# A change to a kernel

A Trainium2 kernel in Tile for eight cores. Each change is traced through the code before it is run; then its result is given, and at the end why.

## The inputs

From the reference program:

~~~python
kernel_name = 'mk_recurrent_d1_jaxref_r8_3e0b0f'
~~~

The reference program's inputs, by name, type and shape, before any split over the cores:

~~~text
L0_attn_x: bfloat16 [8, 512, 128]
L0_attn_Wq: bfloat16 [128, 128]
L0_attn_Wk: bfloat16 [128, 128]
L0_attn_Wv: bfloat16 [128, 128]
L0_attn_Wo: bfloat16 [128, 128]
L0_attn_compressibility: bfloat16 [16, 1, 1]
L0_attn_phase_threshold: bfloat16 [16, 1, 1]
L0_ffn_norm1_w: bfloat16 [128]
L0_ffn_norm2_w: bfloat16 [128]
L0_ffn_wq: bfloat16 [128, 128]
L0_ffn_wk: bfloat16 [128, 128]
L0_ffn_wv: bfloat16 [128, 128]
L0_ffn_wo: bfloat16 [128, 128]
L0_ffn_router_w: bfloat16 [128, 8]
L0_ffn_sh_gate: bfloat16 [128, 256]
L0_ffn_sh_up: bfloat16 [128, 256]
L0_ffn_sh_down: bfloat16 [256, 128]
L0_ffn_e_gate: bfloat16 [8, 128, 256]
L0_ffn_e_up: bfloat16 [8, 128, 256]
L0_ffn_e_down: bfloat16 [8, 256, 128]
~~~

## The kernel

This version passes the check below. Lines that stand in the diff are not repeated here, as marked.

~~~python
import numpy as np
import ml_dtypes
import concourse.bass as bass
import concourse.tile as tile
from concourse import mybir
F32 = mybir.dt.float32
BF = mybir.dt.bfloat16
F16 = mybir.dt.float16
AF = mybir.ActivationFunctionType
OP = mybir.AluOpType
AX = mybir.AxisListType
RSQ8 = 8.0**-0.5
def input_shard_spec():
    return {"L0_attn_x": (("core_a", "core_b", "hbm"), None, None)}
# ... lines 15 to 23 stand in the diff
    selA = np.zeros((16, 4, 128), np.float32)
    for g in range(2):
        for pp in range(128):
            i, b, r = pp // 32, (pp % 32) // 16, pp % 16
            h = 4 * i + 2 * g + b
            if r < 8:
                selA[h, 2 * g, pp] = 1.0
            elif r == 8:
                selA[h, 2 * g + 1, pp] = 1.0
    f32 = np.concatenate([maskB, maskA, oneA, iota, ident], axis=1).astype(np.float32)
# ... lines 34 to 40 stand in the diff
    nc = tc.nc
    out = outs[0]
    cf_np, sA_np, cb_np, sE_np = _consts()
    cf_d = nc.inline_tensor(cf_np, name="consts_f")
    sA_d = nc.inline_tensor(sA_np, name="consts_sa")
    cb_d = nc.inline_tensor(cb_np, name="consts_b")
    sE_d = nc.inline_tensor(sE_np, name="consts_se")
    I = {k[3:]: v[tuple(slice(None) for _ in v.shape)] for k, v in ins.items()}
# ... lines 49 to 61 stand in the diff
        nc.scalar.dma_start(out=cb[:], in_=cb_d[:, :])
        wA = sb("wA", [128, 4, 128], BF)
        small = sb("small", [128, 4], BF)
        nc.scalar.dma_start(out=small[0:16, 2:3], in_=I["attn_compressibility"].rearrange("h a b -> h (a b)"))
        nc.sync.dma_start(out=wA[:, 0, :], in_=I["attn_Wq"][:, :])
        nc.scalar.dma_start(out=small[0:16, 3:4], in_=I["attn_phase_threshold"].rearrange("h a b -> h (a b)"))
        nc.sync.dma_start(out=wA[:, 1, :], in_=I["attn_Wk"][:, :])
        nc.scalar.preload_act_table_set("natural_log_exp_and_others")
        selA = sb("selA", [16, 512])
        nc.sync.dma_start(out=selA[:], in_=sA_d[:, :])
        cf = sb("cf", cf_np.shape)
        nc.sync.dma_start(out=cf[:], in_=cf_d[:, :])
        wB = sb("wB", [128, 4, 128], BF)
        nc.gpsimd.dma_start(out=wA[:, 2, :], in_=I["attn_Wv"][:, :])
        nc.gpsimd.dma_start(out=wB[:, 0, :], in_=I["ffn_wq"][:, :])
        nc.sync.dma_start(out=wB[:, 1, :], in_=I["ffn_wk"][:, :])
        nc.sync.dma_start(out=small[:, 0:1], in_=I["ffn_norm1_w"].unsqueeze(1))
        nc.sync.dma_start(out=wB[:, 2, :], in_=I["ffn_wv"][:, :])
        nc.sync.dma_start(out=wA[:, 3, :], in_=I["attn_Wo"][:, :])
        nc.sync.dma_start(out=wB[:, 3, :], in_=I["ffn_wo"][:, :])
        nc.sync.dma_start(out=small[:, 1:2], in_=I["ffn_norm2_w"].unsqueeze(1))
        rw = sb("rw", [128, 8], BF)
        nc.sync.dma_start(out=rw[:], in_=I["ffn_router_w"][:, :])
        selE = sb("selE", [8, 1024], BF)
        nc.sync.dma_start(out=selE[:], in_=sE_d[:, :])
        gw = sb("gw", [128, 9, 256], BF)
        uw = sb("uw", [128, 9, 256], BF)
        dw = sb("dw", [128, 9, 2, 128], BF)
        nc.sync.dma_start(out=gw[:, 8, :], in_=I["ffn_sh_gate"][:, :])
        nc.sync.dma_start(out=uw[:, 8, :], in_=I["ffn_sh_up"][:, :])
        nc.sync.dma_start(out=dw[:, 8], in_=I["ffn_sh_down"].rearrange("(f p) d -> p f d", p=128))
        for h in range(2):
            es = slice(4 * h, 4 * h + 4)
            nc.sync.dma_start(out=gw[:, es, :], in_=I["ffn_e_gate"][es].rearrange("e d f -> d e f"))
            nc.sync.dma_start(out=uw[:, es, :], in_=I["ffn_e_up"][es].rearrange("e d f -> d e f"))
            nc.sync.dma_start(
# ... lines 98 to 107 stand in the diff
        nc.gpsimd.memset(wqA[:].bitcast(F32), 0.0)
        nc.gpsimd.memset(wkA[:].bitcast(F32), 0.0)
        vA = sb("vA", [128, 16, 2, 96], BF)
        vB = sb("vB", [128, 16, 2, 96], F16)
        for v in (vA, vB):
            nc.gpsimd.memset(v[:, :, :, 16:48].bitcast(F32), 0.0)
            for mh in range(2):
                nc.gpsimd.memset(v[:, :, mh, :].rearrange("p a (m c) -> p a m c", c=48)[:, :, :, 8:16], 1.0)
        st = sb("st", [128, 4, 6])
        mv = sb("mv", [128, 4, 2])
        for t in range(4):
            nc.vector.bn_stats(st[:, t, :], x[:, t, :])
        for t in range(4):
            nc.vector.bn_aggr(mv[:, t, :], st[:, t, :])
        vv = sb("vv", [128, 2, 4])
        nc.vector.tensor_scalar(vv[:, 0, :], mv[:, :, 1], 1e-5, None, op0=OP.add)
        nc.vector.tensor_scalar(vv[:, 1, :], mv[:, :, 1], 1.0 + 1e-6, 1e-11, op0=OP.mult, op1=OP.add)
        lv = sb("lv", [128, 2, 4])
        nc.scalar.activation(lv[:], vv[:], AF.Ln)
        rr = sb("rr", [128, 2, 4])
        nc.scalar.activation(rr[:], lv[:], AF.Exp, scale=-0.5)
        rA, rB = rr[:, 0, :], rr[:, 1, :]
        xn = sb("xn", [128, 4, 128], BF)
        hn = sb("hn", [128, 4, 128])
        xn32 = sb("xn32", [128, 4, 128])
        for t in range(4):
            nc.vector.tensor_scalar(xn[:, t, :], x[:, t, :], mv[:, t, 0:1], rA[:, t : t + 1], op0=OP.subtract, op1=OP.mult)
        sv = sb("sv", [16, 8])
        nc.scalar.activation(sv[:, 0:1], small[0:16, 2:3], AF.Abs)
        nc.scalar.activation(sv[:, 1:2], sv[:, 0:1], AF.Exp, scale=-1.0)
        nc.scalar.activation(sv[:, 2:3], sv[:, 1:2], AF.Ln, bias=1.0)
        nc.vector.tensor_scalar(sv[:, 3:4], small[0:16, 2:3], 0.0, 1e-6, op0=OP.max, op1=OP.add)
        nc.vector.tensor_tensor(sv[:, 4:5], sv[:, 2:3], sv[:, 3:4], op=OP.add)
# ... lines 141 to 453 stand in the diff
                    for f in range(2):
                        nc.tensor.matmul(pu[:, 256 * f : 256 * f + 256], lhsT=uw[:, e, 128 * f : 128 * f + 128], rhs=src, start=True, stop=True)
                    sg = wrk.tile([128, 512], BF, tag="sg", name="sg", bufs=4)
# ... lines 457 to 471 stand in the diff
~~~

## The check

Each version is built for the chip and then run in the instruction-level simulator with its race detector on. The run must end, and the outputs must be finite and agree with the reference within bounds. A version can fail by a data race, a semaphore race, a deadlock, NaN or inf, wrong values, a read of memory that it has not written, or a refusal by the build. The simulator fills memory that was never written with NaN and refuses most reads of bytes that still belong to an earlier tile. Tile gives a tile its slot at its first write; tiles of one tag take their slots in the order in which the code first writes them, while other ready work may be reordered; a deadlock over slots is found when the kernel is built. The race detector takes semaphore waits and drains, with what follows from them, as order. Queue order serves between TensorE's matmuls and transposes, except in the row-tile case below; on another engine it does not order a compute instruction's write after an earlier compute instruction's read, whatever the distance. It also counts as data races, when nothing orders them, two engines on one PSUM bank and 32-partition quadrant, reads included; two matmuls from different row tiles of one tiling mode into one bank and quadrant; and two Pool instructions in which different Q7 cores both read or both write the same 16 partitions, the cores being counted from each operand's start partition. A wait on an engine's compute instruction covers its earlier compute instructions. Most reads of SBUF or PSUM bytes last written under another tensor's name are refused, padding included.

## Change 1, to the kernel above

~~~diff
--- before.py
+++ after.py
@@ -15,9 +15,9 @@
 def _consts():
     p = np.arange(128)
     ident = np.eye(128, dtype=np.float32)
-    negmask = -(p[:, None] <= p[None, :]).astype(np.float32)
+    causal = (p[:, None] <= p[None, :]).astype(np.float32)
     rep = (p % 32) // 8
-    maskB = np.stack([rep % 2, rep // 2], axis=1).astype(np.float32)
+    maskB = np.stack([rep == 2, rep == 1, np.where(p % 32 // 2 == 12, -1.0, 0.0)], axis=1).astype(np.float32)
     maskA = (((p[:, None] % 32) // 16 == np.arange(2)[None, :]) & (p[:, None] % 16 < 8)).astype(np.float32)
     oneA = (((p[:, None] % 32) // 16 == np.arange(2)[None, :]) & (p[:, None] % 16 == 8)).astype(np.float32)
     iota = np.tile(np.arange(8, dtype=np.float32)[None, :], (128, 1))
@@ -34,7 +34,7 @@
     selE = np.zeros((8, 8, 128), np.float32)
     for e in range(8):
         selE[e, e, :] = 1.0
-    bf = np.concatenate([ident, negmask, negmask], axis=1)
+    bf = np.concatenate([ident, causal, causal], axis=1)
     b16 = ml_dtypes.bfloat16
     return f32, selA.reshape(16, 512), bf.astype(b16), selE.reshape(8, 1024).astype(b16)
 def kernel(tc, ins, outs):
@@ -49,13 +49,15 @@
     with (
         tc.sbuf_pool(name="cst", bufs=1) as cst,
         tc.sbuf_pool(name="wrk", bufs=2) as wrk,
-        tc.psum_pool(name="pss", bufs=2) as pss,
-        tc.psum_pool(name="psw", bufs=4) as psw,
+        tc.psum_pool(name="pss", bufs=3) as pss,
+        tc.psum_pool(name="psa", bufs=1) as psa,
     ):
         def sb(name, shape, dt=F32):
             return cst.tile(list(shape), dt, name=name)
-        def pw(shape=(128, 512), dt=F32):
-            return psw.tile(list(shape), dt, tag="w", name="w")
+        def ps2(dt=F32):
+            return pss.tile([128, 2, 512 if dt == F32 else 1024], dt, tag="s", name="s")
+        def bankof(tag, shape=(128, 512), dt=F32):
+            return psa.tile(list(shape), dt, tag=tag, name=tag)
         x = sb("x", [128, 4, 128], BF)
         nc.sync.dma_start(out=x[:], in_=I["attn_x"][0].rearrange("(p t) d -> p t d", t=4))
         cb = sb("cb", cb_np.shape, BF)
@@ -98,10 +100,10 @@
                 out=dw[:, es].rearrange("p e f d -> p (e f) d"),
                 in_=I["ffn_e_down"][es].rearrange("e (f p) d -> p (e f) d", p=128),
             )
-        maskB, maskA, oneA, iota = cf[:, 0:2], cf[:, 2:4], cf[:, 4:6], cf[:, 6:14]
-        identf = cf[:, 14:142]
-        identb, negmask = cb[:, 0:128], cb[:, 128:384]
-        mhalf = sb("mhalf", [128, 4])
+        maskB, oneB, maskA, oneA, iota = cf[:, 0:2], cf[:, 2:3], cf[:, 3:5], cf[:, 5:7], cf[:, 7:15]
+        identf = cf[:, 15:143]
+        identb, causal = cb[:, 0:128], cb[:, 128:384]
+        mhalf = sb("mhalf", [128, 2])
         nc.gpsimd.memset(mhalf[:], -0.5)
         wqA = sb("wqA", [128, 2, 128], BF)
         wkA = sb("wkA", [128, 2, 128], BF)
@@ -141,313 +143,341 @@
         nc.vector.reciprocal(sv[:, 5:6], sv[:, 4:5])
         nc.vector.tensor_scalar(sv[:, 6:7], sv[:, 5:6], RSQ8, None, op0=OP.mult)
         nc.vector.scalar_tensor_tensor(sv[:, 7:8], small[0:16, 3:4], -1.0, sv[:, 5:6], op0=OP.mult, op1=OP.mult)
-        ptw = pw((128, 512), BF)
+        ptw = ps2(BF)
         for n in range(2):
-            nc.tensor.transpose(ptw[:, 128 * n : 128 * n + 128], wA[:, n, :], identb)
+            nc.tensor.transpose(ptw[:, 0, 128 * n : 128 * n + 128], wA[:, n, :], identb)
         for n, dst in enumerate((wqA, wkA)):
-            src = ptw[:, 128 * n : 128 * n + 128].rearrange("p (i g c) -> p g i c", i=4, g=2)
+            src = ptw[:, 0, 128 * n : 128 * n + 128].rearrange("p (i g c) -> p g i c", i=4, g=2)
             for g in range(2):
                 d = dst[:, g, :].rearrange("p (c s) -> p c s", s=16)[:, :, 0:8]
                 nc.scalar.activation(d, src[:, g].rearrange("p i (b d) -> p i b d", b=2), AF.Copy)
-        psc = pw((128, 4))
+        pxt = ps2(BF)
+        for t in range(4):
+            nc.tensor.transpose(pxt[:, 0, 128 * t : 128 * t + 128], xn[:, t, :], identb)
+        xT = sb("xT", [128, 512], BF)
+        nc.scalar.activation(xT[:].rearrange("c (p t) -> c t p", t=4), pxt[:, 0, 0:512].rearrange("c (t p) -> c t p", t=4), AF.Copy)
+        psc = ps2()
         for g in range(2):
-            nc.tensor.matmul(psc[:, 2 * g : 2 * g + 1], lhsT=selA[:, 256 * g : 256 * g + 128], rhs=sv[:, 6:7], start=True, stop=True)
-            nc.tensor.matmul(psc[:, 2 * g + 1 : 2 * g + 2], lhsT=selA[:, 256 * g + 128 : 256 * g + 256], rhs=sv[:, 7:8], start=True, stop=True)
+            nc.tensor.matmul(psc[:, 0, 2 * g : 2 * g + 1], lhsT=selA[:, 256 * g : 256 * g + 128], rhs=sv[:, 6:7], start=True, stop=True)
+            nc.tensor.matmul(psc[:, 0, 2 * g + 1 : 2 * g + 2], lhsT=selA[:, 256 * g + 128 : 256 * g + 256], rhs=sv[:, 7:8], start=True, stop=True)
         sbA = sb("sbA", [128, 4])
-        nc.vector.tensor_copy(sbA[:], psc[:])
+        nc.vector.tensor_copy(sbA[:], psc[:, 0, 0:4])
         nrm = sb("nrm", [128, 2])
         nc.gpsimd.tensor_copy(nrm[:, 0:1], small[:, 0:1])
-        pxt = pw((128, 512), BF)
         for t in range(4):
-            nc.tensor.transpose(pxt[:, 128 * t : 128 * t + 128], xn[:, t, :], identb)
-        xT = sb("xT", [128, 512], BF)
-        nc.scalar.activation(xT[:].rearrange("c (p t) -> c t p", t=4), pxt[:].rearrange("c (t p) -> c t p", t=4), AF.Copy)
-        for t in range(4):
-            nc.vector.tensor_scalar(hn[:, t, :], x[:, t, :], mv[:, t, 0:1], rB[:, t : t + 1], op0=OP.subtract, op1=OP.mult)
+            nc.gpsimd.tensor_scalar(hn[:, t, :], x[:, t, :], mv[:, t, 0:1], rB[:, t : t + 1], op0=OP.subtract, op1=OP.mult)
         qA = sb("qA", [128, 2, 512], BF)
         kA = sb("kA", [128, 4, 512], BF)
         def projA(g):
-            pq = pw()
-            nc.tensor.matmul(pq[:], lhsT=wqA[:, g, :], rhs=xT[:], start=True, stop=True)
-            nc.vector.tensor_scalar(qA[:, g, :], pq[:], sbA[:, 2 * g : 2 * g + 1], sbA[:, 2 * g + 1 : 2 * g + 2], op0=OP.mult, op1=OP.add)
-            pk = pw()
-            nc.tensor.matmul(pk[:], lhsT=wkA[:, g, :], rhs=xT[:], start=True, stop=True)
+            pq = ps2()
+            nc.tensor.matmul(pq[:, 0, :], lhsT=wqA[:, g, :], rhs=xT[:], start=True, stop=True)
+            nc.tensor.matmul(pq[:, 1, :], lhsT=wkA[:, g, :], rhs=xT[:], start=True, stop=True)
+            nc.vector.tensor_scalar(qA[:, g, :], pq[:, 0, :], sbA[:, 2 * g : 2 * g + 1], sbA[:, 2 * g + 1 : 2 * g + 2], op0=OP.mult, op1=OP.add)
             for b in range(2):
                 if b == 0 and g == 0:
-                    nc.scalar.activation(kA[:, 2 * g + b, :], pk[:], AF.Identity, bias=oneA[:, b : b + 1], scale=maskA[:, b : b + 1])
+                    nc.scalar.activation(kA[:, 2 * g + b, :], pq[:, 1, :], AF.Identity, bias=oneA[:, b : b + 1], scale=maskA[:, b : b + 1])
                 else:
-                    nc.vector.tensor_scalar(kA[:, 2 * g + b, :], pk[:], maskA[:, b : b + 1], oneA[:, b : b + 1], op0=OP.mult, op1=OP.add)
-        projA(0)
+                    nc.vector.tensor_scalar(kA[:, 2 * g + b, :], pq[:, 1, :], maskA[:, b : b + 1], oneA[:, b : b + 1], op0=OP.mult, op1=OP.add)
         wvo = sb("wvo", [128, 2, 128], BF)
-        for n in range(2):
-            ptv = pw((128, 128), BF)
-            nc.tensor.transpose(ptv[:], wA[:, 2 + n, :], identb)
-            nc.vector.tensor_copy(wvo[:, n, :], ptv[:])
-        pht = pw()
-        for t in range(4):
-            nc.tensor.transpose(pht[:, 128 * t : 128 * t + 128], hn[:, t, :], identf)
         hT = sb("hT", [128, 512], BF)
         hL = sb("hL", [128, 512], BF)
-        nc.vector.tensor_scalar(hT[:], pht[:], nrm[:, 0:1], None, op0=OP.mult)
-        nc.vector.scalar_tensor_tensor(hL[:], pht[:], nrm[:, 0:1], hT[:], op0=OP.mult, op1=OP.subtract)
         wrep = sb("wrep", [128, 2, 4, 4, 4, 8], BF)
-        for m in range(4):
+        nc.gpsimd.memset(wrep[:].rearrange("p n m i r d -> p (n m i) r d")[:, :, 3, :], 0.0)
+        qkB = sb("qkB", [128, 2, 4, 512], BF)
+        def wv_prep():
+            ptv = ps2(BF)
             for n in range(2):
+                nc.tensor.transpose(ptv[:, 0, 128 * n : 128 * n + 128], wA[:, 2 + n, :], identb)
+            nc.vector.tensor_copy(wvo[:].rearrange("p n c -> p (n c)"), ptv[:, 0, 0:256])
+        def h_prep():
+            pht = ps2()
+            for t in range(4):
+                nc.tensor.transpose(pht[:, 0, 128 * t : 128 * t + 128], hn[:, t, :], identf)
+            nc.vector.tensor_scalar(hT[:], pht[:, 0, :], nrm[:, 0:1], None, op0=OP.mult)
+            nc.vector.scalar_tensor_tensor(hL[:], pht[:, 0, :], nrm[:, 0:1], hT[:], op0=OP.mult, op1=OP.subtract)
+        def wrep_prep(n):
+            for m in range(4):
                 src = wB[:, n, :].rearrange("p (i m d) -> p m i d", i=4, m=4)[:, m]
-                nc.gpsimd.tensor_copy(wrep[:, n, m], src.unsqueeze(2).broadcast_to([128, 4, 4, 8]))
+                nc.gpsimd.tensor_copy(wrep[:, n, m, :, 0:3, :], src.unsqueeze(2).broadcast_to([128, 4, 3, 8]))
         def vproj(dst, parts, w):
-            pv = pw()
+            pv = ps2()
             for t in range(4):
                 for n, lhs in enumerate(parts):
-                    nc.tensor.matmul(pv[:, 128 * t : 128 * t + 128], lhsT=lhs[:, 128 * t : 128 * t + 128], rhs=w, start=n == 0, stop=n == len(parts) - 1)
-            src = pv[:].rearrange("p (a h m c) -> p a h m c", a=16, h=2, m=2)
+                    nc.tensor.matmul(pv[:, 0, 128 * t : 128 * t + 128], lhsT=lhs[:, 128 * t : 128 * t + 128], rhs=w, start=n == 0, stop=n == len(parts) - 1)
+            src = pv[:, 0, :].rearrange("p (a h m c) -> p a h m c", a=16, h=2, m=2)
             for mh in range(2):
                 d = dst[:, :, mh, :].rearrange("p a (m c) -> p a m c", c=48)[:, :, :, 0:8]
                 nc.vector.tensor_copy(d, src[:, :, mh])
-        qkB = sb("qkB", [128, 2, 4, 512], BF)
-        def projB(n, m):
-            pq = pw()
-            w = wrep[:, n, m].rearrange("p i r d -> p (i r d)")
-            nc.tensor.matmul(pq[:], lhsT=w, rhs=hT[:], start=True, stop=False)
-            nc.tensor.matmul(pq[:], lhsT=w, rhs=hL[:], start=False, stop=True)
-            hm = wrk.tile([128, 512], BF, tag="hm", name="hm", bufs=3)
-            nc.vector.tensor_scalar(hm[:], pq[:], maskB[:, n : n + 1], None, op0=OP.mult)
-            nc.vector.tensor_tensor(qkB[:, n, m, :], pq[:], hm[:], op=OP.subtract)
+        def projB(m):
+            pq = ps2()
+            for n in range(2):
+                w = wrep[:, n, m].rearrange("p i r d -> p (i r d)")
+                nc.tensor.matmul(pq[:, n, :], lhsT=w, rhs=hT[:], start=True, stop=False)
+                nc.tensor.matmul(pq[:, n, :], lhsT=w, rhs=hL[:], start=False, stop=True)
+            hm = wrk.tile([128, 2, 512], BF, tag="hm", name="hm", bufs=2)
+            nc.vector.tensor_scalar(hm[:, 0, :], pq[:, 0, :], maskB[:, 0:1], None, op0=OP.mult)
+            nc.vector.tensor_scalar(hm[:, 1, :], pq[:, 1, :], maskB[:, 1:2], oneB, op0=OP.mult, op1=OP.add)
+            nc.vector.tensor_tensor(qkB[:, :, m, :], pq[:], hm[:], op=OP.subtract)
         acc = {}
-        def bank(which, mh):
-            if (which, mh) not in acc:
-                acc[which, mh] = pw()
-            return acc[which, mh]
+        def bank(key, tag):
+            if key not in acc:
+                acc[key] = bankof(tag)
+            return acc[key]
         def vsl(v, kt, i, m):
             return v[:, kt * 4 + i, m // 2, 32 * (m % 2) : 32 * (m % 2) + 32]
-        def unitB(m, kt, p):
-            ps = pss.tile([128, 2, 512], F32, tag="s", name="s")
-            for j in range(2):
-                i = 2 * p + j
-                r = slice(32 * i, 32 * i + 32)
-                nc.tensor.matmul(ps[:, j, :], lhsT=qkB[r, 1, m, 128 * kt : 128 * kt + 128], rhs=qkB[r, 0, m, :], start=True, stop=True)
-            P = wrk.tile([128, 2, 512], BF, tag="PB", name="PB", bufs=6)
-            nc.scalar.activation(P[:], ps[:], AF.Exp, scale=RSQ8)
-            def av():
-                first, last = (m % 2 == 0 and kt == 0), (m % 2 == 1 and kt == 3)
-                X = bank("B", m // 2)
-                for j in range(2):
-                    i = 2 * p + j
-                    nc.tensor.matmul(X[32 * i : 32 * i + 32, :], lhsT=vsl(vB, kt, i, m), rhs=P[:, j, :], start=first, stop=last, skip_group_check=True)
-            return av
-        def unitA(m, p, kind):
-            g = m // 2
-            n = (512, 512, 256)[kind]
-            ndiag = (128, 256, 128)[kind]
-            pieces = (((0, 0, 0, 512),), ((3, 0, 384, 128), (1, 128, 128, 384)), ((2, 0, 256, 256),))[kind]
-            ps = pss.tile([128, 2, 512], F32, tag="s", name="s")
-            for kt, c, q0, nq in pieces:
+        def s_B(hf, m, kp, p):
+            ps = ps2()
+            for k in range(2):
+                kt = 2 * kp + k
                 for j in range(2):
                     i = 2 * p + j
                     r = slice(32 * i, 32 * i + 32)
-                    nc.tensor.matmul(ps[:, j, c : c + nq], lhsT=kA[r, m, 128 * kt : 128 * kt + 128], rhs=qA[r, g, q0 : q0 + nq], start=True, stop=True)
-            T = wrk.tile([128, 2, 512], F32, tag="T", name="T", bufs=6)
-            nc.scalar.activation(T[:, :, 0:n], ps[:, :, 0:n], AF.Tanh)
-            S = wrk.tile([128, 2, 512], F32, tag="S", name="S", bufs=4)
-            sq = nc.vector if kind == 1 and p == 0 else nc.gpsimd
-            sq.tensor_tensor(S[:, :, 0:n], T[:, :, 0:n], T[:, :, 0:n], op=OP.mult)
-            P = wrk.tile([128, 2, 512], BF, tag="PA", name="PA", bufs=8)
-            mk = negmask[:, 0:ndiag].unsqueeze(1).broadcast_to([128, 2, ndiag])
-            nc.vector.scalar_tensor_tensor(P[:, :, 0:ndiag], S[:, :, 0:ndiag], -1.0, mk, op0=OP.add, op1=OP.mult)
-            nc.vector.tensor_scalar(P[:, :, ndiag:n], S[:, :, ndiag:n], -1.0, 1.0, op0=OP.mult, op1=OP.add)
-            def av():
-                X = bank("A", m // 2)
-                for kt, c, q0, nq in pieces:
-                    first = m % 2 == 0 and kt == 0
-                    last = m % 2 == 1 and kt == 2
-                    for j in range(2):
-                        i = 2 * p + j
-                        nc.tensor.matmul(X[32 * i : 32 * i + 32, q0 : q0 + nq], lhsT=vsl(vA, kt, i, m), rhs=P[:, j, c : c + nq], start=first, stop=last, skip_group_check=True)
-            return av
-        def finish(which, mh, Z, eps):
-            X = bank(which, mh)
+                    nc.tensor.matmul(ps[:, j, 256 * k : 256 * k + 256], lhsT=qkB[r, 1, m, 128 * kt : 128 * kt + 128], rhs=qkB[r, 0, m, 256 * hf : 256 * hf + 256], start=True, stop=True)
+            return ps
+        def act_B(hf, m, kp, p, ps):
+            P = wrk.tile([128, 2, 2, 256], BF, tag="PB", name="PB", bufs=6)
+            nc.scalar.activation(P[:].rearrange("p a b c -> p (a b c)"), ps[:].rearrange("p a b -> p (a b)"), AF.Exp, scale=RSQ8)
+            return P
+        def av_B(hf, m, kp, Ps):
+            X = bank(("B", hf), "accB")
+            for k in range(2):
+                kt = 2 * kp + k
+                first, last = (m % 2 == 0 and kt == 0), (m % 2 == 1 and kt == 3)
+                for i in range(4):
+                    nc.tensor.matmul(X[32 * i : 32 * i + 32, 256 * (m // 2) : 256 * (m // 2) + 256], lhsT=vsl(vB, kt, i, m), rhs=Ps[i // 2][:, i % 2, k, :], start=first, stop=last, skip_group_check=True)
+        A_N = (512, 512, 256)
+        A_D = (128, 256, 128)
+        A_P = (((0, 0, 0, 512),), ((3, 0, 384, 128), (1, 128, 128, 384)), ((2, 0, 256, 256),))
+        def s_A(m, p, kind):
+            ps = ps2()
+            for kt, c, q0, nq in A_P[kind]:
+                for j in range(2):
+                    i = 2 * p + j
+                    r = slice(32 * i, 32 * i + 32)
+                    nc.tensor.matmul(ps[:, j, c : c + nq], lhsT=kA[r, m, 128 * kt : 128 * kt + 128], rhs=qA[r, m // 2, q0 : q0 + nq], start=True, stop=True)
+            return ps
+        def act_A(m, p, kind, ps):
+            n = A_N[kind]
+            T = wrk.tile([128, 2, 512], F32, tag="T", name="T", bufs=12)
+            nc.scalar.activation(T[:, :, 0:n], ps[:, :, 0:n], AF.Sigmoid, scale=2.0)
+            return T
+        def dve_A(m, p, kind, T):
+            n, nd = A_N[kind], A_D[kind]
+            P = wrk.tile([128, 2, 512], BF, tag="PA", name="PA", bufs=12)
+            nc.vector.scalar_tensor_tensor(P[:, :, 0:n], T[:, :, 0:n], -1.0, T[:, :, 0:n], op0=OP.add, op1=OP.mult)
+            mk = causal[:, 0:nd].unsqueeze(1).broadcast_to([128, 2, nd])
+            nc.gpsimd.tensor_tensor(P[:, :, 0:nd], P[:, :, 0:nd], mk, op=OP.mult)
+            return P
+        def av_A(m, p, kind, P):
+            X = bank(("A", m // 2), "accA")
+            for kt, c, q0, nq in A_P[kind]:
+                first = m % 2 == 0 and kt == 0
+                last = m % 2 == 1 and kt == 2
+                for j in range(2):
+                    i = 2 * p + j
+                    nc.tensor.matmul(X[32 * i : 32 * i + 32, q0 : q0 + nq], lhsT=vsl(vA, kt, i, m), rhs=P[:, j, c : c + nq], start=first, stop=last, skip_group_check=True)
+        ZA = sb("ZA", [128, 16, 32], F16)
+        sA = sb("sA", [128, 512])
+        def finish_A(mh):
+            X = bank(("A", mh), "accA")
             TX = wrk.tile([128, 16, 2, 16], F32, tag="TX", name="TX", bufs=2)
             nc.vector.transpose(TX[:].rearrange("p a b c -> p (a b c)"), X[:])
-            den = TX[:, :, :, 8]
-            rc = wrk.tile([128, 16, 2], F32, tag="rc", name="rc", bufs=2)
-            if eps:
-                nc.vector.tensor_scalar(rc[:], den, eps, None, op0=OP.add)
-                den = rc[:]
             rd = wrk.tile([128, 16, 2], F32, tag="rd", name="rd", bufs=2)
-            nc.vector.reciprocal(rd[:], den)
-            zz = Z[:].rearrange("p a (h m d) -> p a h m d", h=2, m=2)[:, :, mh]
+            nc.vector.tensor_scalar(rd[:], TX[:, :, :, 8], -2.5e-7, None, op0=OP.add)
+            nc.vector.reciprocal(rd[:], rd[:])
+            zz = ZA[:].rearrange("p a (h m d) -> p a h m d", h=2, m=2)[:, :, mh]
             nc.vector.tensor_tensor(zz, TX[:, :, :, 0:8], rd[:].unsqueeze(3).broadcast_to([128, 16, 2, 8]), op=OP.mult)
-        ZB = sb("ZB", [128, 16, 32], F16)
-        ZA = sb("ZA", [128, 16, 32], F16)
-        Alist = [("A", m, p, kind) for m in range(4) for p in range(2) for kind in range(3)]
-        Blist = [("B", m, kt, p) for m in range(4) for kt in range(4) for p in range(2)]
-        order = Alist[:3]
-        na, nb = 3, 0
-        while na < len(Alist) or nb < len(Blist):
-            if nb < len(Blist) and (na >= 16 or (na - 3) * 32 > nb * 13):
-                order.append(Blist[nb])
-                nb += 1
-            elif nb < len(Blist) and na >= 16:
-                order.append(Blist[nb])
-                nb += 1
-            else:
-                order.append(Alist[na])
-                na += 1
-        projB(0, 0)
-        projB(1, 0)
-        vproj(vA, (xT,), wvo[:, 0, :])
-        vproj(vB, (hT, hL), wB[:, 2, :])
-        projA(1)
-        extra = {2: (0, 1), 4: (1, 1), 8: (0, 2), 10: (1, 2), 16: (0, 3), 18: (1, 3)}
-        pend = []
-        def flush(n):
-            nonlocal pend
-            for due, f, done in [z for z in pend if z[0] <= n]:
-                f()
-                if done:
-                    done()
-            pend = [z for z in pend if z[0] > n]
-        left = {}
-        for u in order:
-            left[u[0], u[1] // 2] = left.get((u[0], u[1] // 2), 0) + 1
-        def mk_done(w, mh):
-            def d():
-                left[w, mh] -= 1
-                if left[w, mh] == 0:
-                    finish(w, mh, ZB if w == "B" else ZA, 0.0 if w == "B" else 1e-6)
-                    if mh == 1:
-                        (postB if w == "B" else postA)()
-            return d
+        def post_A():
+            ctxA = sb("ctxA", [128, 512], F16)
+            nc.vector.transpose(ctxA[:], ZA[:].rearrange("p a b -> p (a b)"))
+            cv = ctxA[:].rearrange("c (p t) -> c t p", t=4)
+            pa = bankof("accA")
+            for t in range(4):
+                nc.tensor.matmul(pa[:, 128 * t : 128 * t + 128], lhsT=cv[:, t, :], rhs=wvo[:, 1, :], start=True, stop=True)
+            nc.vector.tensor_copy(sA[:], pa[:])
         X2 = sb("X2", [128, 512])
         h2b = sb("h2b", [128, 512], BF)
         xe = sb("xe", [128, 8, 512], BF)
-        sA = sb("sA", [128, 512])
-        def postB():
-            ctxB = sb("ctxB", [128, 512], F16)
-            nc.vector.transpose(ctxB[:], ZB[:].rearrange("p a b -> p (a b)"))
-            px = pw()
-            for t in range(4):
-                nc.tensor.matmul(px[:, 128 * t : 128 * t + 128], lhsT=ctxB[:, 128 * t : 128 * t + 128], rhs=wB[:, 3, :], start=True, stop=True)
-            nc.vector.tensor_tensor(X2[:], px[:], xn32[:].rearrange("p t d -> p (t d)"), op=OP.add)
-            ms = sb("ms", [128, 4])
-            junk = sb("junk", [128, 512])
-            for t in range(4):
+        def chain(hf):
+            def w(name, shape, dt=F32):
+                return wrk.tile(list(shape), dt, tag=name, name=name, bufs=2)
+            hs = slice(256 * hf, 256 * hf + 256)
+            cs = [slice(256 * hf + 128 * t, 256 * hf + 128 * t + 128) for t in range(2)]
+            ctx, X = w("ctxB", [128, 256], F16), bank(("B", hf), "accB")
+            TX = w("TXB", [128, 2, 8, 2, 16])
+            nc.vector.transpose(TX[:].rearrange("p h a b c -> p (h a b c)"), X[:])
+            rd = w("rdB", [128, 2, 8, 2])
+            nc.vector.reciprocal(rd[:], TX[:, :, :, :, 8])
+            Z = w("ZB", [128, 8, 32], F16)
+            for mh in range(2):
+                zz = Z[:].rearrange("p a (h m d) -> p a h m d", h=2, m=2)[:, :, mh]
+                nc.vector.tensor_tensor(zz, TX[:, mh, :, :, 0:8], rd[:, mh].unsqueeze(3).broadcast_to([128, 8, 2, 8]), op=OP.mult)
+            nc.vector.transpose(ctx[:], Z[:].rearrange("p a b -> p (a b)"))
+            yield
+            px = bankof("accA")
+            for t in range(2):
+                nc.tensor.matmul(px[:, 128 * t : 128 * t + 128], lhsT=ctx[:, 128 * t : 128 * t + 128], rhs=wB[:, 3, :], start=True, stop=True)
+            nc.vector.tensor_tensor(X2[:, hs], px[:, 0:256], xn32[:].rearrange("p t d -> p (t d)")[:, hs], op=OP.add)
+            ms, junk, r2 = w("ms", [128, 2]), w("junk", [128, 256]), w("r2", [128, 2])
+            for t in range(2):
+                nc.vector.scalar_tensor_tensor(junk[:, 128 * t : 128 * t + 128], X2[:, cs[t]], 1.0 / 128, X2[:, cs[t]], op0=OP.mult, op1=OP.mult, accum_out=ms[:, t : t + 1])
+            nc.vector.tensor_scalar(ms[:], ms[:], 1e-6, None, op0=OP.add)
+            nc.gpsimd.tensor_tensor(r2[:], ms[:], mhalf[:], op=OP.pow)
+            yield
+            h2, ph2 = w("h2", [128, 256]), bankof("accA")
+            for t in range(2):
                 c = slice(128 * t, 128 * t + 128)
-                nc.vector.scalar_tensor_tensor(junk[:, c], X2[:, c], 1.0 / 128, X2[:, c], op0=OP.mult, op1=OP.mult, accum_out=ms[:, t : t + 1])
-            nc.vector.tensor_scalar(ms[:], ms[:], 1e-6, None, op0=OP.add)
-            r2 = sb("r2", [128, 4])
-            nc.gpsimd.tensor_tensor(r2[:], ms[:], mhalf[:], op=OP.pow)
-            h2 = sb("h2", [128, 512])
-            ph2 = pw()
-            for t in range(4):
-                c = slice(128 * t, 128 * t + 128)
-                nc.vector.tensor_scalar(h2[:, c], X2[:, c], r2[:, t : t + 1], None, op0=OP.mult)
+                nc.vector.tensor_scalar(h2[:, c], X2[:, cs[t]], r2[:, t : t + 1], None, op0=OP.mult)
                 nc.tensor.transpose(ph2[:, c], h2[:, c], identf)
-            h2l = sb("h2l", [128, 512], BF)
-            nc.vector.tensor_scalar(h2b[:], ph2[:], nrm[:, 1:2], None, op0=OP.mult)
-            nc.vector.scalar_tensor_tensor(h2l[:], ph2[:], nrm[:, 1:2], h2b[:], op0=OP.mult, op1=OP.subtract)
-            pl = pw((128, 4, 8))
-            for t in range(4):
-                c = slice(128 * t, 128 * t + 128)
-                nc.tensor.matmul(pl[:, t, :], lhsT=h2b[:, c], rhs=rw[:], start=True, stop=False)
-                nc.tensor.matmul(pl[:, t, :], lhsT=h2l[:, c], rhs=rw[:], start=False, stop=True)
-            lg = sb("lg", [128, 4, 8])
+            h2l = w("h2l", [128, 256], BF)
+            nc.vector.tensor_scalar(h2b[:, hs], ph2[:, 0:256], nrm[:, 1:2], None, op0=OP.mult)
+            nc.vector.scalar_tensor_tensor(h2l[:], ph2[:, 0:256], nrm[:, 1:2], h2b[:, hs], op0=OP.mult, op1=OP.subtract)
+            yield
+            pl = bankof("accA", (128, 2, 8))
+            for t in range(2):
+                nc.tensor.matmul(pl[:, t, :], lhsT=h2b[:, cs[t]], rhs=rw[:], start=True, stop=False)
+                nc.tensor.matmul(pl[:, t, :], lhsT=h2l[:, 128 * t : 128 * t + 128], rhs=rw[:], start=False, stop=True)
+            lg, mx, ix = w("lg", [128, 2, 8]), w("mx", [128, 2, 8]), w("ix", [128, 2, 8], mybir.dt.uint32)
             nc.vector.tensor_copy(lg[:], pl[:])
-            mx = sb("mx", [128, 4, 8])
-            ix = sb("ix", [128, 4, 8], mybir.dt.uint32)
-            for t in range(4):
+            for t in range(2):
                 nc.vector.max(mx[:, t, :], lg[:, t, :])
-            ee = sb("ee", [128, 4, 8])
-            nc.vector.tensor_tensor(ee[:], mx[:], mx[:, :, 0:1].broadcast_to([128, 4, 8]), op=OP.subtract)
-            ex = sb("ex", [128, 4, 8])
-            nc.scalar.activation(ex[:], ee[:], AF.Exp)
-            for t in range(4):
+            ee, th = w("ee", [128, 2, 8]), w("th", [128, 2, 8])
+            nc.vector.tensor_tensor(ee[:], mx[:], mx[:, :, 0:1].broadcast_to([128, 2, 8]), op=OP.subtract)
+            nc.scalar.activation(th[:], ee[:], AF.Tanh, scale=0.5)
+            for t in range(2):
                 nc.vector.max_index(ix[:, t, :], mx[:, t, :], lg[:, t, :])
-            ixf = sb("ixf", [128, 4, 2])
+            ixf = w("ixf", [128, 2, 2])
             nc.vector.tensor_copy(ixf[:], ix[:, :, 0:2])
-            sm = sb("sm", [128, 4])
-            nc.vector.reduce_sum(sm[:], ex[:], axis=AX.X)
-            rs = sb("rs", [128, 4])
-            nc.vector.reciprocal(rs[:], sm[:])
-            dd = sb("dd", [128, 4])
-            nc.vector.scalar_tensor_tensor(dd[:], ex[:, :, 1], -1.0, rs[:], op0=OP.add, op1=OP.mult)
-            e2 = sb("e2", [128, 4])
-            nc.scalar.activation(e2[:], dd[:], AF.Exp)
-            oh = sb("oh", [128, 2, 4, 8])
-            io = iota.unsqueeze(1).broadcast_to([128, 4, 8])
+            oh = w("oh", [128, 2, 2, 8])
+            io = iota.unsqueeze(1).broadcast_to([128, 2, 8])
             for k in range(2):
-                nc.vector.tensor_tensor(oh[:, k], io, ixf[:, :, k : k + 1].broadcast_to([128, 4, 8]), op=OP.is_equal)
-            w12 = sb("w12", [128, 4, 2])
-            den2 = sb("den2", [128, 4])
-            nc.vector.tensor_scalar(den2[:], e2[:], 1.0, None, op0=OP.add)
-            nc.vector.reciprocal(w12[:, :, 0], den2[:])
-            nc.vector.tensor_tensor(w12[:, :, 1], w12[:, :, 0], e2[:], op=OP.mult)
+                nc.vector.tensor_tensor(oh[:, k], io, ixf[:, :, k : k + 1].broadcast_to([128, 2, 8]), op=OP.is_equal)
+            yield
+            om, sm, dd, u = w("om", [128, 2, 8]), w("sm", [128, 2]), w("dd", [128, 2]), w("u", [128, 2])
+            nc.vector.tensor_scalar(om[:], th[:], -1.0, 1.0, op0=OP.mult, op1=OP.add)
+            nc.vector.reciprocal(om[:], om[:])
+            nc.vector.scalar_tensor_tensor(om[:], th[:], 1.0, om[:], op0=OP.add, op1=OP.mult)
+            nc.vector.reduce_sum(sm[:], om[:], axis=AX.X)
+            nc.vector.reciprocal(sm[:], sm[:])
+            nc.vector.scalar_tensor_tensor(dd[:], om[:, :, 1], -1.0, sm[:], op0=OP.add, op1=OP.mult)
+            nc.scalar.activation(u[:], dd[:], AF.Tanh, scale=-0.5)
+            w12 = w("w12", [128, 2, 2])
+            nc.vector.tensor_scalar(w12[:, :, 0], u[:], 0.5, 0.5, op0=OP.mult, op1=OP.add)
+            nc.vector.tensor_scalar(w12[:, :, 1], u[:], -0.5, 0.5, op0=OP.mult, op1=OP.add)
             for k in range(2):
-                nc.vector.tensor_tensor(oh[:, k], oh[:, k], w12[:, :, k : k + 1].broadcast_to([128, 4, 8]), op=OP.mult)
-            cmb = sb("cmb", [128, 4, 8], BF)
+                nc.vector.tensor_tensor(oh[:, k], oh[:, k], w12[:, :, k : k + 1].broadcast_to([128, 2, 8]), op=OP.mult)
+            cmb = w("cmb", [128, 2, 8], BF)
             nc.vector.tensor_tensor(cmb[:], oh[:, 0], oh[:, 1], op=OP.add)
-            pct = pw((128, 512), BF)
-            for t in range(4):
+            yield
+            pct, cT = bankof("accA", (128, 1024), BF), w("cT", [8, 256], BF)
+            for t in range(2):
                 nc.tensor.transpose(pct[0:8, 128 * t : 128 * t + 128], cmb[:, t, :], identb)
-            cT = sb("cT", [8, 512], BF)
-            nc.vector.tensor_copy(cT[:], pct[0:8, :])
-            for e in range(8):
-                pc = pw()
-                nc.tensor.matmul(pc[:], lhsT=selE[:, 128 * e : 128 * e + 128], rhs=cT[:], start=True, stop=True)
-                cbs = wrk.tile([128, 512], BF, tag="cbs", name="cbs", bufs=3)
-                nc.scalar.activation(cbs[:], pc[:], AF.Copy)
-                nc.gpsimd.tensor_tensor(xe[:, e, :], cbs[:], h2b[:], op=OP.mult)
-        def postA():
-            ctxA = sb("ctxA", [128, 512], F16)
-            nc.vector.transpose(ctxA[:], ZA[:].rearrange("p a b -> p (a b)"))
-            cv = ctxA[:].rearrange("c (p t) -> c t p", t=4)
-            pa = pw()
-            for t in range(4):
-                nc.tensor.matmul(pa[:, 128 * t : 128 * t + 128], lhsT=cv[:, t, :], rhs=wvo[:, 1, :], start=True, stop=True)
-            nc.vector.tensor_copy(sA[:], pa[:])
-        for n, u in enumerate(order):
-            av = unitA(*u[1:]) if u[0] == "A" else unitB(*u[1:])
-            pend.append((n + (6 if u[0] == "A" else 2), av, mk_done(u[0], u[1] // 2)))
-            if n in extra:
-                projB(*extra[n])
-            if n == 12:
-                nc.gpsimd.tensor_copy(nrm[:, 1:2], small[:, 1:2])
-                for t in range(4):
-                    nc.gpsimd.tensor_scalar(xn32[:, t, :], x[:, t, :], mv[:, t, 0:1], rA[:, t : t + 1], op0=OP.subtract, op1=OP.mult)
-            flush(n)
-        flush(10**9)
+            nc.vector.tensor_copy(cT[:], pct[0:8, 0:256])
+            for g in range(2):
+                yield
+                pc = ps2()
+                for k in range(4):
+                    e = 4 * g + k
+                    nc.tensor.matmul(pc[:, k // 2, 256 * (k % 2) : 256 * (k % 2) + 256], lhsT=selE[:, 128 * e : 128 * e + 128], rhs=cT[:], start=True, stop=True)
+                pcv = pc[:].rearrange("p a (b n) -> p (a b) n", b=2)
+                nc.vector.tensor_tensor(xe[:, 4 * g : 4 * g + 4, hs], pcv, h2b[:, hs].unsqueeze(1).broadcast_to([128, 4, 256]), op=OP.mult)
+        units = [("A", m, p, kind) for m in range(4) for kind in range(3) for p in range(2)]
+        units += [("B", hf, m, kp, p) for hf in range(2) for m in range(4) for kp in range(2) for p in range(2)]
+        n_A = 24
+        def a_due(n):
+            ready = 12.0 + 0.96 * n + 2.5 * (n > 8) + 2.5 * (n > 14)
+            return int(1 + ((ready - 9.5) / 0.76 if ready < 29 else n_A + (ready - 29) / 0.9))
         every = [sb(f"every{h}", [128, 8, 256], BF) for h in range(2)]
         mine = [sb(f"mine{h}", [128, 256], BF) for h in range(2)]
         eorder = [8] + list(range(8))
         xf = x[:].rearrange("p t d -> p (t d)")
         ov = out.rearrange("r (p t) d -> p r t d", t=4)
-        with tc.collective(replica_groups=[list(range(8))], shared_outs=[every[0][:], every[1][:]], sems=2) as cc:
-            def down(hf, py, hh, e, first, last):
-                for f in range(2):
-                    for tt in range(2):
-                        nc.tensor.matmul(py[:, 128 * tt : 128 * tt + 128], lhsT=hh[:, 256 * f + 128 * tt : 256 * f + 128 * tt + 128], rhs=dw[:, e, f, :], start=first and f == 0 and tt == 0, stop=last and f == 1, skip_group_check=True)
-            def final(hf, py):
-                hs = slice(256 * hf, 256 * hf + 256)
-                fin = wrk.tile([128, 256], F32, tag="fin", name="fin")
-                nc.vector.tensor_tensor(fin[:], py[:], X2[:, hs], op=OP.add)
-                gg = wrk.tile([128, 256], F32, tag="gg", name="gg")
-                nc.scalar.activation(gg[:], fin[:], AF.Silu)
-                nc.vector.tensor_tensor(gg[:], gg[:], sA[:, hs], op=OP.mult)
-                nc.vector.tensor_tensor(mine[hf][:], gg[:], xf[:, hs], op=OP.add)
-                cc.remote_dma_broadcast_einops(every[hf][:], mine[hf][:], remote_sem=cc.sems[hf], repeat="R p f -> S p R f")
-            todo = []
-            k = 0
-            for hf in range(2):
-                hs = slice(256 * hf, 256 * hf + 256)
-                py = pw((128, 256))
-                for n, e in enumerate(eorder):
-                    if k % 3 == 2:
-                        pg, pu = pw(), pw()
-                        pg, pu = pg[:], pu[:]
-                    else:
-                        pr = pss.tile([128, 2, 512], F32, tag="s", name="s")
-                        pg, pu = pr[:, 0, :], pr[:, 1, :]
-                    k += 1
+        with tc.manual_schedule():
+            projA(0)
+            todo = {}
+            def at(step, f, *a):
+                todo.setdefault(step, []).append((f, a))
+            at(0, wrep_prep, 0)
+            at(1, wrep_prep, 1)
+            at(1, wv_prep)
+            at(3, vproj, vA, (xT,), wvo[:, 0, :])
+            at(5, h_prep)
+            at(7, projA, 1)
+            at(9, projB, 0)
+            at(11, vproj, vB, (hT, hL), wB[:, 2, :])
+            at(15, projB, 1)
+            at(27, projB, 2)
+            at(31, projB, 3)
+            def pool_misc():
+                nc.gpsimd.tensor_copy(nrm[:, 1:2], small[:, 1:2])
+                for t in range(4):
+                    nc.gpsimd.tensor_scalar(xn32[:, t, :], x[:, t, :], mv[:, t, 0:1], rA[:, t : t + 1], op0=OP.subtract, op1=OP.mult)
+            at(26, pool_misc)
+            ch = [chain(0), chain(1)]
+            def step_chain(hf):
+                next(ch[hf], None)
+            b1 = n_A + 16
+            for k, s in enumerate((0, 3, 6, 8, 10, 12, 13, 14)):
+                at(b1 + s + 1, step_chain, 0)
+            state = {}
+            dq = []
+            def s_of(n):
+                if n < len(units):
+                    u = units[n]
+                    state[n] = (s_A if u[0] == "A" else s_B)(*u[1:])
+            last_a = max(a_due(n | 1) for n in range(n_A))
+            for n in range(n_A):
+                due = a_due(n | 1)
+                def go(n=n):
+                    av_A(*units[n][1:], state.pop(("P", n)))
+                    if n == 11:
+                        finish_A(0)
+                    if n == 23:
+                        finish_A(1)
+                        post_A()
+                at(due, go)
+            s_of(0)
+            s_of(1)
+            for n in range(len(units)):
+                s_of(n + 2)
+                u = units[n]
+                if u[0] == "A":
+                    T = act_A(*u[1:], state.pop(n))
+                    state["P", n] = dve_A(*u[1:], T)
+                else:
+                    state["P", n] = act_B(*u[1:], state.pop(n))
+                    if u[4]:
+                        at(n + 1, av_B, *u[1:4], (state.pop(("P", n - 1)), state.pop(("P", n))))
+                for f, a in todo.pop(n, []):
+                    f(*a)
+            for k in sorted(todo):
+                for f, a in todo[k]:
+                    f(*a)
+            with tc.collective(replica_groups=[list(range(8))], shared_outs=[every[0][:], every[1][:]], sems=2) as cc:
+                def down(hf, py, hh, e, first, last):
+                    for f in range(2):
+                        for tt in range(2):
+                            nc.tensor.matmul(py[:, 128 * tt : 128 * tt + 128], lhsT=hh[:, 256 * f + 128 * tt : 256 * f + 128 * tt + 128], rhs=dw[:, e, f, :], start=first and f == 0 and tt == 0, stop=last and f == 1, skip_group_check=True)
+                def final(hf, py):
+                    hs = slice(256 * hf, 256 * hf + 256)
+                    fin = wrk.tile([128, 256], F32, tag="fin", name="fin")
+                    nc.vector.tensor_tensor(fin[:], py[:, 0:256], X2[:, hs], op=OP.add)
+                    gg = wrk.tile([128, 256], F32, tag="gg", name="gg")
+                    nc.scalar.activation(gg[:], fin[:], AF.Silu)
+                    nc.vector.tensor_tensor(gg[:], gg[:], sA[:, hs], op=OP.mult)
+                    nc.vector.tensor_tensor(mine[hf][:], gg[:], xf[:, hs], op=OP.add)
+                    cc.remote_dma_broadcast_einops(every[hf][:], mine[hf][:], remote_sem=cc.sems[hf], repeat="R p f -> S p R f")
+                pend = []
+                step_chain(1)
+                chain_at = {0: 1, 1: 1, 3: 1, 4: 1, 6: 1, 7: 2, 8: 1}
+                for k in range(18):
+                    hf, n = divmod(k, 9)
+                    e = eorder[n]
+                    hs = slice(256 * hf, 256 * hf + 256)
+                    if n == 0:
+                        py = bankof("accB" if hf == 0 else "accA")
+                    pr = ps2()
+                    pg, pu = pr[:, 0, :], pr[:, 1, :]
                     src = h2b[:, hs] if e == 8 else xe[:, e, hs]
                     for f in range(2):
                         nc.tensor.matmul(pg[:, 256 * f : 256 * f + 256], lhsT=gw[:, e, 128 * f : 128 * f + 128], rhs=h2b[:, hs], start=True, stop=True)
@@ -457,15 +487,17 @@
                     nc.scalar.activation(sg[:], pg, AF.Silu)
                     hh = wrk.tile([128, 512], BF, tag="hh", name="hh", bufs=4)
                     nc.vector.tensor_tensor(hh[:], pu, sg[:], op=OP.mult)
-                    todo.append((down, (hf, py, hh, e, n == 0, n == 8)))
+                    pend.append((down, (hf, py, hh, e, n == 0, n == 8)))
                     if n == 8:
-                        todo.append((final, (hf, py)))
-                    while len(todo) > 2:
-                        f_, a_ = todo.pop(0)
+                        pend.append((final, (hf, py)))
+                    while len(pend) > 2:
+                        f_, a_ = pend.pop(0)
                         f_(*a_)
-            for f_, a_ in todo:
-                f_(*a_)
-            for hf in range(2):
-                cc.wait_inc(cc.sems[hf], 16, acquire=[every[hf][:]])
-                for q in range(2):
-                    (nc.sync, nc.scalar)[q].dma_start(out=ov[:, 4 * q : 4 * q + 4, 2 * hf : 2 * hf + 2, :], in_=every[hf][:, 4 * q : 4 * q + 4, :].rearrange("p r (t d) -> p r t d", t=2))
+                    for _ in range(chain_at.get(k, 0)):
+                        step_chain(1)
+                for f_, a_ in pend:
+                    f_(*a_)
+                for hf in range(2):
+                    cc.wait_inc(cc.sems[hf], 16, acquire=[every[hf][:]])
+                    for q in range(2):
+                        (nc.sync, nc.scalar)[q].dma_start(out=ov[:, 4 * q : 4 * q + 4, 2 * hf : 2 * hf + 2, :], in_=every[hf][:, 4 * q : 4 * q + 4, :].rearrange("p r (t d) -> p r t d", t=2))
~~~

### Trace

1. Hunks in order.
 - `_consts`: `negmask` becomes positive `causal`; `maskB` grows to 3 columns.
 - Pools: `pss` has 3 slots of two banks; `psa` has one-bank tags `accA` and `accB`; `pw` is gone.
 - `cf` columns shift by one; `oneB` is new; `mhalf` is [128,2].
 - Body: the prologue uses `ps2`; `hn` moves to Pool; `wrep` slot 3 is zeroed; projections become step functions; A uses Sigmoid; B is split in query halves; `chain(hf)` replaces `postB`; everything from `projA(0)` runs under `manual_schedule`.
 - Tail: FFN with `pend`, `py` in `accB` then `accA`; output code is indented.

2. Constants. `maskB` 3 + `maskA` 2 + `oneA` 2 + `iota` 8 + `ident` 128 = 143. Slices 0:2, 2:3, 3:5, 5:7, 7:15 and 15:143 match. `p % 32 // 2 == 12` is true for rows 24 and 25 of each 32.

3. Does the B score keep its value? `wrep[..., 3, :]` is zero, so pq is 0 in rep 3. For n=0, `hm` is bf16(q) in rep 2 only: qkB holds q-high, q-high, q-low, 0. For n=1, `hm = pq*maskB1 + oneB`: k-high, k-low, k-high, and rep 3 gives 0-(-1)=1 in rows 24 and 25. The q side there is 0, so the ones add nothing. The sum is hi·hi+hi·lo+lo·hi; only lo·lo is lost. Rep 3 is written by the memset and reps 0:3 by `wrep_prep`, so every weight byte has a writer.

4. A score. σ(2s): `(T-1)*T` = -σ(1-σ) = -(1-tanh²)/4. The Pool product with `causal` zeroes masked entries: `nd` 128, 256, 128 covers the diagonals of kt 0, 3 and 1, and 2. Numerator and denominator both carry -1/4; eps becomes `-2.5e-7` = -1e-6/4. The ratio is preserved and the denominator never crosses zero.

5. PSUM banks: 3×2+1+1 = 8, exact. A BF `ps2` is 1024×2 B = one bank per half, the same 4 KiB.
 Are three slots enough? At step n, `s_of(n+2)` needs a third slot while n and n+1 are unread. Before it, any todo tile of step n-1 has been written and read in program order. `act` of n then frees a slot for todo tiles; each is consumed before the next `ps2`. Step 1, `wv_prep`: live 2 and 3, plus `ptv`; step 2 asks for s(4) after `ptv` was copied out. A strict ring would instead hand s(4) the slot of tile 2, which is unread. The printed code does not show the slot policy; with slots taken from whichever is free there is no cycle.

6. Due steps. a_due(n|1): n=1 gives 5, 3→8, 5→10, 7→13, 9→18, 11→21, 13→23 or 24 (17.48/0.76 sits at 23), 15→27, 17→29, 19→31, 21→34, 23→36. All are at or after the step that makes P, so `state.pop(("P", n))` finds its key.
 `PA` bufs=12: at step 21 live are 10..21 = 12; at 23 live are 12..23 = 12. P[22] needs P[10], consumed at 21. It just fits. `PB` 6 holds about three to four.

7. Data before use. `vproj` of vA at step 3 follows `wv_prep` at 1 and precedes the first av at 5. `projA(1)` at 7 precedes s(12) at step 10. `projB(0)` at 9 follows `h_prep` at 5 and precedes s(24) at 22. `projB(1)` at 15 precedes s(28) at 26; `projB(2)` at 27 precedes s(32) at 30; `projB(3)` at 31 precedes s(36) at 34. vB comes at 11. `pool_misc` at 26 precedes the chain. No early read.

8. `accA` and `accB` lifetimes. A half 0 ends with `finish_A(0)` at 21; half 1 first writes at 23/24, `post_A` at 36. Chain 0 takes `accA` at 44 onward. For `accB`, the last half-0 av is at 40, chain step 0 reads at 41, and the first half-1 av (n=41) is at 42. The last av, key 56, runs in the trailing `sorted(todo)` loop; `step_chain(1)` then reads it before `py` takes `accB`. Chain 1 needs 8 calls: one before the loop and 1+1+1+1+1+2 through k=7; the call at k=8 meets an exhausted generator and `None` absorbs it. `xe` of half 1 is ready for k=10, and `py` on `accA` follows the last chain use. Each reuse waits only on earlier code.

9. Written bits in B. With m=2, kt=0, `start=True` clears the bits of the whole bank per quadrant, as the Trainium skill's PSUM page says, including columns 0:256. Are these still accumulating? No: m 0 and 1 finished all kt before; data stays. Columns 256:512 then open. A starts with kind 0 over all 512 columns, for p=0 and p=1 in their own quadrants.

10. Row tiles. In `s_B`, bank j receives only i=2p+j for both k; the other row tile goes to the other bank. `s_A` is likewise. Slot reuse passes through an ACT or DVE read. av matmuls use K=128 with four column quadrants. ACT and DVE both read `pq[:, 1, :]` in `projA(0)`, a same-bank pair of readers; Tile serializes such a pair within one tensor.

11. Halves of B. X column is 256*mh + q; TXB [2,8,2,16] splits as mh, block, m%2, c; `Z` (h m d) is restored and transposed, so `ctx[:, 128t..]` is tile 2hf+t, matching `X2[:, hs]` and hT's t-major order. Softmax: (1+th)/(1-th) = exp(ee), 1-th ≥ 1 as ee ≤ 0. u = tanh(-dd/2), weights 0.5±0.5u match 1/(1+e2) and its complement. `pc` is two banks of two experts; pcv is [128,4,256]. The shapes agree.

12. Legality. Pool touches only SBUF, `hn`, `wrep`, P and `r2` among it. DVE operations have at most one PSUM input. The Pool operands all start at partition 0, so cores do not cross.

13. SBUF bytes. `cst` adds to about 85,620. `wrk`: T 49,152, PA 24,576, PB 12,288, hm 4,096, sg, hh, fin and gg 12,288, TX and TXB 8,192, others about 9,936: 120,528. Total 206,148 against about 208 KiB; about 6.5 KiB remain, enough for rounding of small tiles.

14. Weighing. No fault was found. The riskiest access is `s_of(n + 2)` taking the third `pss` slot beside todo tiles; it closes with `act_A`/`act_B` of n standing before the todo loop, given free-slot choice. The residue is how `manual_schedule` treats slots and an enclosed collective, which no printed line shows; a failure there would most likely be a deadlock at build. The forecast is a pass.

Verdict before the run: it passes the check (chance of passing: 75 in 100).

### Result

The version passed the check.

## Why change 1 passed

A near version read memory that it had not written, or went out of bounds:

~~~text
concourse.bass_interp.WorkerFailure: Worker process crashed during simulation: 1 (exit code 1), 2 (exit code 1), 3 (exit code 1), 4 (exit code 1), 5 (exit code 1), 6 (exit code 1), 7 (exit code 1), 8 (exit code 1)
Worker 1 raised RuntimeError: Attempt to read data for sbuf tensor wrep_225 (id: 40) accessed memory that's partially uninitialized
(The other workers' errors are in this exception's `raised`, and on stderr.)
~~~

From that version to this one (the hunks that bear on the fault; 3 others are left out):

~~~diff
--- before.py
+++ after.py
@@ -183,4 +183,5 @@
         hL = sb("hL", [128, 512], BF)
         wrep = sb("wrep", [128, 2, 4, 4, 4, 8], BF)
+        nc.gpsimd.memset(wrep[:].rearrange("p n m i r d -> p (n m i) r d")[:, :, 3, :], 0.0)
         qkB = sb("qkB", [128, 2, 4, 512], BF)
         def wv_prep():
~~~

The place it could most easily have broken is the fourth replica of `wrep`. `wrep_prep` now copies only `wrep[:, n, m, :, 0:3, :]`, yet `projB` feeds the whole of `wrep[:, n, m].rearrange("p i r d -> p (i r d)")` to the matmul as weights.

The line that keeps it right is `nc.gpsimd.memset(wrep[:].rearrange("p n m i r d -> p (n m i) r d")[:, :, 3, :], 0.0)`. It writes 32 blocks of 8 columns, 256 of the tensor's 1024 per partition; the copies write the other 768.

The near version lacks that line. Its message names `wrep_225` as "partially uninitialized", which fits those 256 columns; the message names no reading instruction, so the reader is likely the first `projB` matmul.

The deciding rule comes from the check and the message: most reads of unwritten bytes are refused, and this one was.

The zeros are also used as values. They make `pq` zero in replica 3, so the q side is 0 there while the k side holds 0 or 1, and the product adds nothing. In the earlier passing kernel the copy broadcast to all four replicas, `[128, 4, 4, 8]`, so no memset was needed. What stale weights would do on a chip is not run.

The trace in hindsight. The forecast was right. Step 3 decided it: "Rep 3 is written by the memset and reps 0:3 by `wrep_prep`" is what the near version's message confirms.

Recounted and agreeing: the due steps 5 to 36, twelve live `PA` tiles at steps 21 and 23, eight calls that finish `chain(1)` by k=7, and 206,148 bytes.

Step 5 rests on a guess, "with slots taken from whichever is free", and step 14 leaves open how `manual_schedule` treats slots and the enclosed collective. The pass settles that this version builds and runs in the simulator; it does not show the slot policy. Step 14 ranked that slot above `wrep`, the place where the near version broke.

To carry over. When a change narrows the copy that fills a weight tile but the matmul still reads the whole tile, count the written columns against the read ones, and find the line that writes the remainder before the first read.
